# Causal masking of the transposed scores in block 0 attention moved from TensorE mask matmuls to a GpSimd select on the exponentials

A Trainium2 kernel in raw Bass, reviewed for correctness before it was run.

## The reference

~~~python
import numpy as np
import jax
import jax.numpy as jnp
def _softmax(x, axis=-1):
    return jax.nn.softmax(x, axis=axis)
def _gelu(x):
    return jax.nn.gelu(x, approximate=True)
def _silu(x):
    return jax.nn.silu(x)
def _sigmoid(x):
    return jax.nn.sigmoid(x)
def _layernorm(x, axis=-1, eps=1e-05):
    m = jnp.mean(x, axis=axis, keepdims=True)
    v = jnp.var(x, axis=axis, keepdims=True)
    return (x - m) / jnp.sqrt(v + eps)
def _scatter_add(tgt, idx, src, axis=0):
    return tgt.at[idx].add(src)
def _segment_sum(src, seg, n):
    return jax.ops.segment_sum(src, seg, n)
kernel_name = 'mk_adaln_d2_jaxref_r8_8c9f8e'
def setup_inputs(seed: int=0):
    np.random.seed(seed)
    _w = jnp.asarray
    def _L0_attn_setup():
        import jax, jax.numpy as jnp
        import numpy as np
        N_EMBD = 128
        N_HEAD = 16
        HEAD_DIM = N_EMBD // N_HEAD
        LATENT_DIM = N_EMBD // 2
        B, T = (4, 256)
        key = jax.random.key(seed)
        ks = jax.random.split(key, 5)
        def init(k, fan_in, fan_out):
            bound = 1.0 / np.sqrt(fan_in)
            return jax.random.uniform(k, (fan_in, fan_out), jnp.float32, -bound, bound)
        return {'x': jax.random.normal(ks[0], (B, T, N_EMBD), jnp.float32), 'Wc_down': init(ks[1], N_EMBD, LATENT_DIM), 'Wq_up': init(ks[2], LATENT_DIM, N_EMBD), 'Wkv_up': init(ks[3], LATENT_DIM, 2 * HEAD_DIM), 'Wc_proj': init(ks[4], N_EMBD, N_EMBD)}
    _L0_attn_in = _L0_attn_setup()
    def _L0_ffn_setup():
        import jax, jax.numpy as jnp
        import numpy as np
        from math import ceil
        CAPACITY_FACTOR = 2.0
        MIN_CAPACITY = 4
        key = jax.random.key(seed)
        ks = jax.random.split(key, 4)
        B, S, D, Di, E = (4, 256, 128, 512, 8)
        x = jax.random.normal(ks[0], (B, S, D), dtype=jnp.float32)
        Wr = jax.random.normal(ks[1], (D, E), dtype=jnp.float32) * D ** (-0.5)
        W1 = jax.random.normal(ks[2], (E, D, Di), dtype=jnp.float32) * D ** (-0.5)
        b1 = jnp.zeros((E, Di), dtype=jnp.float32)
        W2 = jax.random.normal(ks[3], (E, Di, D), dtype=jnp.float32) * Di ** (-0.5)
        b2 = jnp.zeros((E, D), dtype=jnp.float32)
        return {'x': x, 'Wr': Wr, 'W1': W1, 'b1': b1, 'W2': W2, 'b2': b2}
    _L0_ffn_in = _L0_ffn_setup()
    _L0_c = _w((lambda *s: np.random.randn(*s).astype(np.float32) * 0.05)(8, 128))
    _L0_wmod = _w((lambda *s: np.random.randn(*s).astype(np.float32) * 0.05)(128, 6 * 128) * 128 ** (-0.5))
    def _L1_attn_setup():
        import jax, jax.numpy as jnp
        import numpy as np
        NUM_HEADS = 16
        D_MODEL = 128
        HEAD_DIM = D_MODEL // NUM_HEADS
        WINDOW = 64
        SCALE = 8.0 / HEAD_DIM
        LN_EPS = 1e-05
        def _layernorm(t, gamma, beta):
            mu = jnp.mean(t, axis=-1, keepdims=True)
            var = jnp.var(t, axis=-1, keepdims=True)
            return (t - mu) * jax.lax.rsqrt(var + LN_EPS) * gamma + beta
        key = jax.random.key(seed)
        ks = jax.random.split(key, 4)
        x = jax.random.normal(ks[0], (4, 1024, D_MODEL), dtype=jnp.float32)
        W_qkv = jax.random.normal(ks[1], (D_MODEL, 3 * D_MODEL), dtype=jnp.float32) * D_MODEL ** (-0.5)
        ln_gamma = jnp.ones((HEAD_DIM,), dtype=jnp.float32)
        ln_beta = jnp.zeros((HEAD_DIM,), dtype=jnp.float32)
        W_proj = jax.random.normal(ks[2], (D_MODEL, D_MODEL), dtype=jnp.float32) * D_MODEL ** (-0.5)
        b_proj = jax.random.normal(ks[3], (D_MODEL,), dtype=jnp.float32) * 0.02
        return {'x': x, 'W_qkv': W_qkv, 'ln_gamma': ln_gamma, 'ln_beta': ln_beta, 'W_proj': W_proj, 'b_proj': b_proj}
    _L1_attn_in = _L1_attn_setup()
    def _L1_ffn_setup():
        import jax, jax.numpy as jnp
        import numpy as np
        DIM = 128
        def _reference_tuple_inner(x, W_r, W_k, W_v, mu_r, mu_k):
            B, T, C = x.shape
            x_prev = jnp.concatenate([jnp.zeros((B, 1, C), x.dtype), x[:, :-1, :]], axis=1)
            xr = mu_r * x + (1.0 - mu_r) * x_prev
            xk = mu_k * x + (1.0 - mu_k) * x_prev
            r = jax.nn.sigmoid(jnp.einsum('btc,dc->btd', xr, W_r))
            k = jnp.einsum('btc,dc->btd', xk, W_k)
            k_act = jnp.square(jax.nn.relu(k))
            out = r * jnp.einsum('btc,dc->btd', k_act, W_v)
            new_state = x[:, -1, :]
            return (out, new_state)
        key = jax.random.key(seed)
        ks = jax.random.split(key, 6)
        B, T, C = (8, 256, DIM)
        x = jax.random.normal(ks[0], (B, T, C), dtype=jnp.float32)
        s = 1.0 / np.sqrt(C)
        W_r = jax.random.uniform(ks[1], (C, C), jnp.float32, -s, s)
        W_k = jax.random.uniform(ks[2], (C, C), jnp.float32, -s, s)
        W_v = jax.random.uniform(ks[3], (C, C), jnp.float32, -s, s)
        mu_r = jax.random.uniform(ks[4], (C,), jnp.float32)
        mu_k = jax.random.uniform(ks[5], (C,), jnp.float32)
        return {'x': x, 'W_r': W_r, 'W_k': W_k, 'W_v': W_v, 'mu_r': mu_r, 'mu_k': mu_k}
    _L1_ffn_in = _L1_ffn_setup()
    _L1_c = _w((lambda *s: np.random.randn(*s).astype(np.float32) * 0.05)(8, 128))
    _L1_wmod = _w((lambda *s: np.random.randn(*s).astype(np.float32) * 0.05)(128, 6 * 128) * 128 ** (-0.5))
    _d = {'L0_attn_x': _L0_attn_in['x'], 'L0_attn_Wc_down': _L0_attn_in['Wc_down'], 'L0_attn_Wq_up': _L0_attn_in['Wq_up'], 'L0_attn_Wkv_up': _L0_attn_in['Wkv_up'], 'L0_attn_Wc_proj': _L0_attn_in['Wc_proj'], 'L0_ffn_Wr': _L0_ffn_in['Wr'], 'L0_ffn_W1': _L0_ffn_in['W1'], 'L0_ffn_b1': _L0_ffn_in['b1'], 'L0_ffn_W2': _L0_ffn_in['W2'], 'L0_ffn_b2': _L0_ffn_in['b2'], 'L0_c': _L0_c, 'L0_wmod': _L0_wmod, 'L1_attn_W_qkv': _L1_attn_in['W_qkv'], 'L1_attn_ln_gamma': _L1_attn_in['ln_gamma'], 'L1_attn_ln_beta': _L1_attn_in['ln_beta'], 'L1_attn_W_proj': _L1_attn_in['W_proj'], 'L1_attn_b_proj': _L1_attn_in['b_proj'], 'L1_ffn_W_r': _L1_ffn_in['W_r'], 'L1_ffn_W_k': _L1_ffn_in['W_k'], 'L1_ffn_W_v': _L1_ffn_in['W_v'], 'L1_ffn_mu_r': _L1_ffn_in['mu_r'], 'L1_ffn_mu_k': _L1_ffn_in['mu_k'], 'L1_c': _L1_c, 'L1_wmod': _L1_wmod}
    _x0 = _d['L0_attn_x']
    _d['L0_attn_x'] = jax.random.normal(jax.random.fold_in(jax.random.key(seed), 1), (8, 512, 128), dtype=_x0.dtype)
    del _x0
    return _d
def reference(L0_attn_x, L0_attn_Wc_down, L0_attn_Wq_up, L0_attn_Wkv_up, L0_attn_Wc_proj, L0_ffn_Wr, L0_ffn_W1, L0_ffn_b1, L0_ffn_W2, L0_ffn_b2, L0_c, L0_wmod, L1_attn_W_qkv, L1_attn_ln_gamma, L1_attn_ln_beta, L1_attn_W_proj, L1_attn_b_proj, L1_ffn_W_r, L1_ffn_W_k, L1_ffn_W_v, L1_ffn_mu_r, L1_ffn_mu_k, L1_c, L1_wmod):
    def _L0_attn_ref(x, Wc_down, Wq_up, Wkv_up, Wc_proj):
        import jax, jax.numpy as jnp
        import numpy as np
        N_EMBD = 128
        N_HEAD = 16
        HEAD_DIM = N_EMBD // N_HEAD
        LATENT_DIM = N_EMBD // 2
        B, T = (4, 256)
        Bsz, Tlen, C = x.shape
        latent = x @ Wc_down
        q = (latent @ Wq_up).reshape(Bsz, Tlen, N_HEAD, HEAD_DIM)
        kv = latent @ Wkv_up
        k, v = (kv[..., :HEAD_DIM], kv[..., HEAD_DIM:])
        scale = 1.0 / np.sqrt(HEAD_DIM)
        att = jnp.einsum('bthd,bsd->bhts', q, k) * scale
        causal = jnp.tril(jnp.ones((Tlen, Tlen), dtype=bool))
        att = jnp.where(causal[None, None], att, -jnp.inf)
        att = jax.nn.softmax(att, axis=-1)
        y = jnp.einsum('bhts,bsd->bthd', att, v).reshape(Bsz, Tlen, C)
        return y @ Wc_proj
    def _L0_ffn_ref(x, Wr, W1, b1, W2, b2):
        import jax, jax.numpy as jnp
        import numpy as np
        from math import ceil
        CAPACITY_FACTOR = 2.0
        MIN_CAPACITY = 4
        B, S, D = x.shape
        E = Wr.shape[1]
        N = B * S
        k = max(MIN_CAPACITY, ceil(N * CAPACITY_FACTOR / E))
        xt = x.reshape(N, D)
        scores = jax.nn.softmax(xt @ Wr, axis=-1)
        G, idx = jax.lax.top_k(scores.T, k)
        X_in = xt[idx]
        h = jax.nn.gelu(jnp.einsum('ekd,edh->ekh', X_in, W1) + b1[:, None, :], approximate=False)
        X_e = jnp.einsum('ekh,ehd->ekd', h, W2) + b2[:, None, :]
        contrib = (G[..., None] * X_e).reshape(E * k, D)
        out = jnp.zeros((N, D), dtype=x.dtype).at[idx.reshape(-1)].add(contrib)
        return out.reshape(B, S, D)
    def _L1_attn_ref(x, W_qkv, ln_gamma, ln_beta, W_proj, b_proj):
        import jax, jax.numpy as jnp
        import numpy as np
        NUM_HEADS = 16
        D_MODEL = 128
        HEAD_DIM = D_MODEL // NUM_HEADS
        WINDOW = 64
        SCALE = 8.0 / HEAD_DIM
        LN_EPS = 1e-05
        def _layernorm(t, gamma, beta):
            mu = jnp.mean(t, axis=-1, keepdims=True)
            var = jnp.var(t, axis=-1, keepdims=True)
            return (t - mu) * jax.lax.rsqrt(var + LN_EPS) * gamma + beta
        B, N, C = x.shape
        nw = N // WINDOW
        xw = x.reshape(B * nw, WINDOW, C)
        qkv = (xw @ W_qkv).reshape(B * nw, WINDOW, 3, NUM_HEADS, HEAD_DIM)
        q, k, v = (qkv[:, :, 0], qkv[:, :, 1], qkv[:, :, 2])
        q = _layernorm(q, ln_gamma, ln_beta)
        k = _layernorm(k, ln_gamma, ln_beta)
        attn = jnp.einsum('bqhd,bkhd->bhqk', q * SCALE, k)
        attn = jax.nn.softmax(attn, axis=-1)
        out = jnp.einsum('bhqk,bkhd->bqhd', attn, v).reshape(B * nw, WINDOW, C)
        out = out @ W_proj + b_proj
        return out.reshape(B, N, C)
    def _L1_ffn_ref(x, W_r, W_k, W_v, mu_r, mu_k):
        import jax, jax.numpy as jnp
        import numpy as np
        DIM = 128
        def _reference_tuple_inner(x, W_r, W_k, W_v, mu_r, mu_k):
            B, T, C = x.shape
            x_prev = jnp.concatenate([jnp.zeros((B, 1, C), x.dtype), x[:, :-1, :]], axis=1)
            xr = mu_r * x + (1.0 - mu_r) * x_prev
            xk = mu_k * x + (1.0 - mu_k) * x_prev
            r = jax.nn.sigmoid(jnp.einsum('btc,dc->btd', xr, W_r))
            k = jnp.einsum('btc,dc->btd', xk, W_k)
            k_act = jnp.square(jax.nn.relu(k))
            out = r * jnp.einsum('btc,dc->btd', k_act, W_v)
            new_state = x[:, -1, :]
            return (out, new_state)
        return _reference_tuple_inner(x, W_r, W_k, W_v, mu_r, mu_k)[0]
    x = L0_attn_x
    mod = (_silu(L0_c) @ L0_wmod).reshape(L0_c.shape[0], 6, 1, -1)
    sa, ca, ga, sb, cb, gb = (mod[:, 0], mod[:, 1], mod[:, 2], mod[:, 3], mod[:, 4], mod[:, 5])
    ga = (2 * (ga >= 0) - 1) * jnp.maximum(jnp.abs(ga), 0.25)
    gb = (2 * (gb >= 0) - 1) * jnp.maximum(jnp.abs(gb), 0.25)
    h = _layernorm(x, axis=-1) * (1 + ca) + sa
    x = x + ga * _L0_attn_ref(h, L0_attn_Wc_down, L0_attn_Wq_up, L0_attn_Wkv_up, L0_attn_Wc_proj)
    h = _layernorm(x, axis=-1) * (1 + cb) + sb
    x = x + gb * _L0_ffn_ref(h, L0_ffn_Wr, L0_ffn_W1, L0_ffn_b1, L0_ffn_W2, L0_ffn_b2)
    mod = (_silu(L1_c) @ L1_wmod).reshape(L1_c.shape[0], 6, 1, -1)
    sa, ca, ga, sb, cb, gb = (mod[:, 0], mod[:, 1], mod[:, 2], mod[:, 3], mod[:, 4], mod[:, 5])
    ga = (2 * (ga >= 0) - 1) * jnp.maximum(jnp.abs(ga), 0.25)
    gb = (2 * (gb >= 0) - 1) * jnp.maximum(jnp.abs(gb), 0.25)
    h = _layernorm(x, axis=-1) * (1 + ca) + sa
    x = x + ga * _L1_attn_ref(h, L1_attn_W_qkv, L1_attn_ln_gamma, L1_attn_ln_beta, L1_attn_W_proj, L1_attn_b_proj)
    h = _layernorm(x, axis=-1) * (1 + cb) + sb
    x = x + gb * _L1_ffn_ref(h, L1_ffn_W_r, L1_ffn_W_k, L1_ffn_W_v, L1_ffn_mu_r, L1_ffn_mu_k)
    return x
_drawn_inputs = setup_inputs
def setup_inputs(seed=0):
    import zlib
    import numpy as np
    out = dict(_drawn_inputs(seed))
    spreads = {'L0_ffn_b1': (0.0, 2.0),
     'L0_ffn_b2': (0.0, 2.0),
     'L1_attn_ln_gamma': (1.0, 0.6),
     'L1_attn_ln_beta': (0.0, 2.0)}
    factors = {'L0_attn_Wc_down': 8.0,
     'L0_attn_Wq_up': 8.0,
     'L0_attn_Wkv_up': 8.0,
     'L0_attn_Wc_proj': 8.0,
     'L1_attn_b_proj': 200.0,
     'L1_ffn_W_r': 8.0,
     'L1_ffn_W_k': 2.997,
     'L1_ffn_W_v': 2.763,
     'L1_ffn_mu_r': 8.0,
     'L1_ffn_mu_k': 4.669,
     'L0_ffn_Wr': 8.0,
     'L0_ffn_W1': 8.0,
     'L0_ffn_W2': 8.0,
     'L1_attn_W_qkv': 8.0,
     'L1_attn_W_proj': 8.0}
    for name, (base, spread) in spreads.items():
        noise = np.random.default_rng([zlib.crc32(name.encode()), seed]).standard_normal(out[name].shape)
        drawn = base * np.exp(spread * noise) if base else spread * noise
        out[name] = jnp.asarray(drawn.astype(out[name].dtype))
    for name, factor in factors.items():
        out[name] = (out[name] * factor).astype(out[name].dtype)
    return out
~~~

## The kernel before

This version passed the check below.

Parts that the change does not touch are left out, as marked.

~~~python
from contextlib import ExitStack
import concourse.bass as bass
from concourse import mybir
F32 = mybir.dt.float32
BF16 = mybir.dt.bfloat16
I32 = mybir.dt.int32
ALU = mybir.AluOpType
ACT = mybir.ActivationFunctionType
AX_X = mybir.AxisListType.X
P = 128
NB, T, D = 8, 512, 128
NT = T // P
NTILE = NB * NT
NH, DH = 16, 8
LAT = 64
NE, DI = 8, 512
CAP = 1024
NC_DI = DI // P
NS = CAP // P
ROW = D + NE
EPS = 1e-5
BIG = 1.0e30
PARTS = 3
NPR = PARTS * PARTS * DH
KR = 96
KM = KR + PARTS
QB = 3
NSTEP = 10
STEPS = [(g, i) for g in range(NT) for i in range(g + 1)]
W1WIN = 64
DIGITS = 15
UNROLL = 5
NCH = 6
# ... lines 34 to 39 left out
GROUPS = max_groups()
NGRP = len(GROUPS)
HEAD_STEPS, BODY_STEPS = 1, 8
SLOTS = 4
# ... lines 44 to 56 left out
PLACES = spread_groups()
CHUNKS = [[k for x in range(SLOTS) for k in PLACES[s, x]] for s in range(NSTEP)]
# ... lines 59 to 72 left out
LEAD, TAIL = 2, 1
MIDDLE = 2
LB = NB - 1
MISC_LAST = {3: [("h2", LB - 2)], 4: [("lg", LB - 2)], 6: [("pj", LB - 1)], 8: [("h2", LB - 1)], 9: [("lg", LB - 1)]}
# ... lines 77 to 80 left out
def misc_order():
    return [u for n in range(-LEAD, NB + TAIL) for s in range(NSTEP) for u in misc_at(n, s)]
TILES = ((0, NT - 1), (NT - 1, NT))
def build(nc, ins, out):
# ... lines 85 to 87 left out
def program(nc, ctx, ins, out):
    def sb(name, shape, dt=F32):
        return ctx.enter_context(nc.sbuf_tensor(name, shape, dt))
    def sem(name):
        return ctx.enter_context(nc.semaphore(name))
    mid = ExitStack()
    a0 = ExitStack()
    def sbm(name, shape, dt=F32):
        return mid.enter_context(nc.sbuf_tensor(name, shape, dt))
    def sb0(name, shape, dt=F32):
        return a0.enter_context(nc.sbuf_tensor(name, shape, dt))
    def dram(name, shape, dt):
        return nc.dram_tensor(name, shape, dt, kind="Internal").ap()
# ... lines 101 to 109 left out
    bank = [a0.enter_context(nc.psum_tensor(f"bank{i}", [P, 512], F32)) for i in range(4)]
    ps_s = [a0.enter_context(nc.psum_tensor(f"ps_s{i}", [P, 1024], F32)) for i in range(2)]
    ps_mx, ps_y, ps_misc = bank[0:2], bank[2], bank[3]
    X = sb("X", [P, NTILE, D])
    ident = sb("ident", [P, P])
    identb = sb("identb", [P, P], BF16)
    maskT = sb("maskT", [P, P], BF16)
    neghalf = sb("neghalf", [P, NT])
    onehot = sb("onehot", [NB, NB, P])
# ... lines 119 to 123 left out
    WT = sb("WT", [P, 3, D])
    GG = sb("GG", [P, NB, D])
    WPG = sb("WPG", [P, NB, D])
    WVG = sb("WVG", [P, NB, D])
    BPG = sb("BPG", [P, NB, D])
    m1 = sb("m1", [P, 2])
    gmean = sb("gmean", [P, 2 * NH])
    w_qkv = sb("w_qkv", [P, 3 * D])
    w_proj = sb("w_proj", [P, D])
    b_proj = sb("b_proj", [P, D])
    w_cm = sb("w_cm", [P, 3, D])
    mu = sb("mu", [P, 2])
    gamma = sb("gamma", [P, 1])
    beta = sb("beta", [P, 1])
    SC = sbm("SC", [P, NE, NTILE])
    w1 = sbm("w1", [P, NE, DI])
    w2 = sbm("w2", [P, NE, NC_DI, D])
    b1T = sbm("b1T", [P, NE, NC_DI])
    maskX = sb0("maskX", [P, P], BF16)
    cT = sb0("cT", [P, 2, NB])
    sT_e = sb0("sT_e", [P, 2, NB])
    siluT = sb0("siluT", [P, 2, NB])
    wmod = sb0("wmod", [P, 2, NCH * D])
    gtmp = sb0("gtmp", [NB, 2, 2, D])
    w_down = sb0("w_down", [P, LAT])
    w_q = sb0("w_q", [LAT, D])
    w_kv = sb0("w_kv", [LAT, 2 * DH])
    w_cp = sb0("w_cp", [P, D])
    w_r = sb0("w_r", [P, NE])
    Q = [sb0(f"Q{i}", [P, NH, T], BF16) for i in range(QB)]
    K = [sb0(f"K{i}", [P, T], BF16) for i in range(QB)]
    VE = [sb0(f"VE{i}", [P, NT, 32]) for i in range(QB)]
    PR = [sb0(f"PR{i}", [P, 4, 512]) for i in range(2)]
    MX = [sb0(f"MX{i}", [P, 64]) for i in range(2)]
# ... lines 158 to 185 left out
    h2T = sb0("h2T", [P, T])
    lgm = sb0("lgm", [P, NT])
    lge = sb0("lge", [P, NT, NE])
    lgx = sb0("lgx", [P, NT, NE])
    lgs = sb0("lgs", [P, NT])
    lgr = sb0("lgr", [P, NT])
    s_x = [sem("x_loaded0"), sem("x_loaded1"), sem("x_loaded_rest")]
    s_w, s_wqkv, s_wrest = sem("weights_loaded"), sem("qkv_weights_loaded"), sem("other_weights_loaded")
    s_eye, s_modT = sem("masks_ready"), sem("mod_columns_done")
    s_qz = sem("queries_cleared")
    s_lw = sem("late_weights_loaded")
    s_phase = sem("phase_done")
    s_downT, s_downT_cp, s_fold, s_fold_cp = (sem("w_down_transposed"), sem("w_down_copied"), sem("w_folded"),
                                              sem("w_fold_copied"))
    s_mod_e, s_silu, s_modps, s_modR = sem("mod_exp"), sem("silu_ready"), sem("mod_ps_full"), sem("mod_rows_done")
    names = ["sT_full", "exp_done", "pv_done", "mx_full", "red_done", "misc_full", "misc_free",
             "mv_rdy", "xn_rdy", "q1_rdy", "q2_rdy", "q3_rdy", "k1_rdy", "k2_rdy", "k3_rdy",
             "m_rdy", "y_ev", "rc_rdy", "yn_rdy", "wg_rdy", "mv2_rdy", "xn2_rdy", "h2_rdy", "lgx_rdy", "tab_rdy"]
    S = {n: sem("a0_" + n) for n in names}
    dnames = ["q_st0", "q_st1", "k_st0", "k_st1", "q_in0", "q_in1", "m_st", "m_in0", "m_in1", "y_st0", "y_st1",
              "yt_in", "lc_in", "r_st", "rl_in", "h_st", "tab_st", "cb_st", "cb_in0", "cb_in1"]
    DS = {n: sem("a0_" + n) for n in dnames}
    s_dve, s_pool = sem("dve_chain"), sem("pool_chain")
    tl_pe, tl_dve, tl_rs = sem("a0_last_pe"), sem("a0_last_dve"), sem("a0_last_rstd")
    tab7 = BPG[:, :, :].rearrange("p b d -> p (b d)")[:, 0:NT * ROW].rearrange("p (i f) -> p i f", f=ROW)
    SCh = WPG[:, 0:2, :].rearrange("p h (e x) -> p h e x", x=P // NE)
    hT7 = GG[:, 0:NT, :].rearrange("p i d -> p (i d)")
    upper, upm, group = WVG[:, 0, :], WVG[:, 1, :], WVG[:, 2, :]
    yrows = xn
    first_weights = [(cT[:, 0, :], ins["L0_c"].rearrange("b d -> d b")), (cT[:, 1, :], ins["L1_c"].rearrange("b d -> d b")),
                     (wmod[:, 0, :], ins["L0_wmod"])]
# ... lines 217 to 242 left out
    def tensor_part(pe):
# ... lines 244 to 254 left out
        def modulation():
# ... lines 256 to 259 left out
            for l in range(2):
                for h in range(2):
                    last = nc.tensor.matmul(ps_s[l][0:NB, h * 512:h * 512 + 384], siluT[:, l, :],
                                            wmod[:, l, h * 384:(h + 1) * 384], start=True, stop=True)
            last.then_inc(s_modps, 1)
        def acquire(u):
            if M0.index[u] >= 1:
                pe.wait_ge(S["misc_free"], M0.index[u])
        def scores_T(b, s, half):
            g, i = STEPS[s]
            if b == 0 and s == 0 and half == 0:
                pe.wait_ge(s_modR, 2)
            if s == 0 and half == 0:
                pe.wait_ge(DS[f"m_in{b % 2}"], 48 * (b // 2 + 1))
            t2 = 2 * (NSTEP * b + s) + half
            if t2 >= 2:
                pe.wait_ge(S["exp_done"], t2 - 1)
            for hh in range(2):
                hg = 2 * half + hh
                last = nc.tensor.matmul(ps_s[half][:, 512 * hh:512 * hh + 512], K[b % QB][0:KM, P * i:P * i + P],
                                        Q[b % QB][0:KM, 4 * hg:4 * hg + 4, P * g:P * g + P],
                                        start=True, stop=(i < g), skip_group_check=(i == g))
            if i == g:
                for c in range(2):
                    part = ps_s[half][:, 512 * c:512 * c + 512].rearrange("p (h q) -> p h q", q=P)
                    eye = bc(identb[64 * c:64 * c + 64, 64 * c:64 * c + 64].unsqueeze(1), [64, 4, 64])
                    for turn in range(2):
                        o = 64 * (c ^ turn)
                        last = nc.tensor.matmul(part[:, :, o:o + 64], (maskT, maskX)[turn][64 * c:64 * c + 64, :], eye,
                                                start=False, stop=(turn == 1), tile_position=(64 * c, 0),
                                                skip_group_check=True)
            last.then_inc(S["sT_full"], 1)
        def values(t, part):
            b, s = divmod(t, NSTEP)
            g, i = STEPS[s]
            if part == 1:
                return
            pe.wait_ge(S["exp_done"], 2 * t + 2)
            if s == 0:
                pe.wait_ge(S["misc_free"], M0.full(("v", b)))
            if i == 0 and NT * b + g >= 1:
                pe.wait_ge(S["y_ev"], NT * b + g)
            for j in range(4):
                last = nc.tensor.matmul(ps_y[32 * j:32 * j + 32, :], VE[b % QB][:, i, :], PR[t % 2][:, j, :],
                                        start=(i == 0), stop=(i == g), tile_position=(0, 32 * j))
            last.then_inc(S["pv_done"], 1)
        def maxima(n, groups):
            for o, k in groups:
                b = n + o
                if not 0 <= b < NB:
                    continue
                g, hs = GROUPS[k]
                G = NGRP * b + k
                w = P * (g + 1)
                if k == 0:
                    pe.wait_ge(DS[f"q_in{b % 2}"], 96 * (b // 2 + 1))
                if G >= 2:
                    pe.wait_ge(S["red_done"], G - 1)
                for x, h in enumerate(hs):
                    nc.tensor.matmul(ps_mx[G % 2][:, x * w:(x + 1) * w], Q[b % QB][0:KR, h, P * g:P * g + P],
                                     K[b % QB][0:KR, 0:w], start=(x == 0), stop=False, skip_group_check=True)
                diag = ps_mx[G % 2][:, 0:len(hs) * w].rearrange("p (x w) -> p x w", w=w)[:, :, w - P:w]
                nc.tensor.matmul(diag, identb[:, :], bc(maskT[:, :].unsqueeze(1), [P, len(hs), P]),
                                 start=False, stop=True, skip_group_check=True).then_inc(S["mx_full"], 1)
        def misc(kind, b):
            acquire((kind, b))
# ... lines 326 to 332 left out
            elif kind == "k":
                pe.wait_ge(S["misc_free"], M0.full(("hT", b)))
                if b == 0:
                    pe.wait_ge(s_fold_cp, 1)
                for i in range(NT):
                    last = nc.tensor.matmul(m[32 * i:32 * i + DH, 0:P], w_fold[:, D:D + DH], hT[:, P * i:P * i + P],
                                            start=True, stop=True, tile_position=(0, 32 * i))
            elif kind == "v":
                for i in range(NT):
                    last = nc.tensor.matmul(m[:, DH * i:DH * i + DH], hT[:, P * i:P * i + P],
                                            w_fold[:, D + DH:D + 2 * DH], start=True, stop=True)
            elif kind == "m":
                pe.wait_ge(S["red_done"], NGRP * (b + 1))
                last = nc.tensor.transpose(m[0:64, 0:P], MX[b % 2][:, :], ident[:, :])
            elif kind == "pj":
# ... lines 348 to 356 left out
            elif kind == "lg":
                for i in range(NT):
                    last = nc.tensor.matmul(m[:, NE * i:NE * i + NE], h2T[:, P * i:P * i + P], w_r[:, :],
                                            start=True, stop=True)
            last.then_inc(S["misc_full"], 1)
        def last_rows_T(g, bank_):
            pe.wait_ge(S["y_ev"], NT * LB + g + 1)
            if g == 0:
                pe.wait_ge(S["red_done"], NGRP * NB)
            elif g < NT - 1:
                pe.wait_ge(tl_dve, g)
            else:
                pe.wait_ge(S["misc_free"], M0.full(("lg", LB - 1)))
            for l in range(4):
                last = nc.tensor.transpose(bank_[:, P * l:P * l + P], ysb[g % 2][:, P * l:P * l + P], ident[:, :])
# ... lines 372 to 428 left out
    def scalar_part(act):
# ... lines 430 to 435 left out
        def full(u):
            act.wait_ge(S["misc_full"], M0.full(u))
        def misc(kind, b):
            m = ps_misc
            if kind == "hT":
# ... lines 441 to 443 left out
                nc.scalar.activation(hT[:, :], m[:, :], ACT.Identity, bias=modT[:, 0, 0, b:b + 1],
                                     scale=modT[:, 0, 1, b:b + 1]).then_inc(S["misc_free"], 1)
            elif kind == "q":
                full((kind, b))
# ... lines 448 to 455 left out
            elif kind == "h2" and b < LB - 2:
                full((kind, b))
                if b >= 1:
                    act.wait_ge(DS["h_st"], 16 * b)
                nc.scalar.activation(h2T[:, :], m[:, :], ACT.Copy).then_inc(S["misc_free"], 1)
        def y_out(Y):
            b, g = divmod(Y, NT)
            act.wait_ge(S["pv_done"], NSTEP * b + STEPS.index((g, g)) + 1)
            if Y - 2 >= NT * LB:
                act.wait_ge(tl_pe, Y - 2 - NT * LB + 1)
# ... lines 466 to 468 left out
        for n in range(-LEAD, NB + TAIL):
            for s in range(NSTEP):
                t = NSTEP * n + s
                if 0 <= n < NB:
                    for half in range(2):
                        act.wait_ge(S["sT_full"], 2 * t + half + 1)
                        if t >= 2:
                            act.wait_ge(S["pv_done"], t - 1)
                        nc.scalar.activation(PR[t % 2][:, 2 * half:2 * half + 2, :],
                                             ps_s[half][:, :].rearrange("p (a f) -> p a f", a=2), ACT.Exp,
                                             scale=DH ** -0.5).then_inc(S["exp_done"], 1)
                if 0 <= t - 1 < NSTEP * NB:
                    b, ps = divmod(t - 1, NSTEP)
# ... lines 482 to 486 left out
                if (s == 8 and 0 <= n - 2 < LB - 2) or (n, s) in ((LB, 5), (NB, 0)):
                    b = n - 2
                    act.wait_ge(S["misc_free"], M0.full(("lg", b)))
                    nc.scalar.activation(lgx[:, :, :], lge[:, :, :], ACT.Exp).then_inc(S["lgx_rdy"], 1)
        for (lo, hi), done in zip(TILES, (10, 15)):
# ... lines 492 to 494 left out
    def vector_part(dve):
# ... lines 496 to 535 left out
        def full(u):
            dve.wait_ge(S["misc_full"], M0.full(u))
        def free(u):
            dve.wait_ge(S["misc_free"], M0.full(u))
        def norm_stats(src, st, m_, rdy):
            for i in range(NT):
# ... lines 542 to 546 left out
        def misc(kind, b):
            m = ps_misc
            if kind == "q":
                dve.wait_ge(S["q1_rdy"], b + 1)
                if b >= 1:
                    dve.wait_ge(S["q3_rdy"], b)
                nc.vector.tensor_tensor(qr[:, :], m[:, :], qs[:, 0, :], ALU.subtract).then_inc(S["misc_free"], 1)
                free((kind, b))
                nc.vector.tensor_copy(qs[:, 1, :], qr[:, :]).then_inc(S["q2_rdy"], 1)
            elif kind == "k":
                dve.wait_ge(S["k1_rdy"], b + 1)
                if b >= 1:
                    dve.wait_ge(S["k3_rdy"], b)
                nc.vector.tensor_tensor(kr[:, :], m[:, 0:P], ks[:, 0, :], ALU.subtract).then_inc(S["misc_free"], 1)
                free((kind, b))
                nc.vector.tensor_copy(ks[:, 1, :], kr[:, :]).then_inc(S["k2_rdy"], 1)
            elif kind == "v":
                full((kind, b))
                nc.vector.tensor_copy(VE[b % QB][:, :, 0:DH],
                                      m[:, 0:NT * DH].rearrange("p (i d) -> p i d", d=DH)).then_inc(S["misc_free"], 1)
            elif kind == "m":
                full((kind, b))
                if b >= 1:
                    dve.wait_ge(DS["m_st"], 16 * b)
                lk(nc.vector.tensor_copy(ms[:, 0, :], m[0:64, 0:P]))
                nc.vector.tensor_tensor(mr[:, :], m[0:64, 0:P], ms[:, 0, :], ALU.subtract).then_inc(S["misc_free"], 1)
                free((kind, b))
                lk(nc.vector.tensor_copy(ms[:, 1, :], mr[:, :]))
                nc.vector.tensor_tensor(ms[:, 2, :], mr[:, :], ms[:, 1, :], ALU.subtract).then_inc(S["m_rdy"], 1)
            elif kind == "pj":
                full((kind, b))
                nc.vector.tensor_tensor(X[:, NT * b:NT * b + NT, :], X[:, NT * b:NT * b + NT, :],
                                        m[:, :].rearrange("p (i d) -> p i d", i=NT), ALU.add).then_inc(S["misc_free"], 1)
            elif kind == "lg":
                full((kind, b))
# ... lines 582 to 585 left out
                nc.vector.tensor_tensor(lge[:, :, :], lg, bc(lgm[:, :].unsqueeze(2), [P, NT, NE]),
                                        ALU.subtract).then_inc(S["misc_free"], 1)
            elif kind == "h2" and b >= LB - 2:
                full((kind, b))
                dve.wait_ge(DS["h_st"], 16 * b)
                nc.vector.tensor_copy(h2T[:, :], m[:, :]).then_inc(S["misc_free"], 1)
        def gates(b, lo, hi, out_):
            dve.wait_ge(S["lgx_rdy"], b + 1 + (b == LB and lo > 0))
# ... lines 594 to 613 left out
        def last_rows(g, bank_, done):
# ... lines 615 to 618 left out
            nc.vector.tensor_tensor(yrows[:, g, :].rearrange("p (j l d) -> p l j d", j=4, l=4), v4[:, :, :, 0:DH],
                                    bc(r4.unsqueeze(3), [P, 4, 4, DH]), ALU.mult).then_inc(tl_dve, 1)
        def last_copy(dst, bank_, k, done):
            lo, hi = TILES[k]
# ... lines 623 to 652 left out
        for n in range(-LEAD, NB + TAIL):
            for s in range(NSTEP):
                for o, k in CHUNKS[s]:
                    b = n + o
                    if 0 <= b < NB:
                        g, hs = GROUPS[k]
                        G = NGRP * b + k
                        w = P * (g + 1)
                        dve.wait_ge(S["mx_full"], G + 1)
                        if k == 0 and b >= 2:
                            dve.wait_ge(S["misc_full"], M0.full(("m", b - 2)))
                        c = NH * g + hs[0]
                        nc.vector.tensor_reduce(MX[b % 2][:, c:c + len(hs)],
                                                ps_mx[G % 2][:, 0:len(hs) * w].rearrange("p (x w) -> p x w", w=w),
                                                AX_X, ALU.max).then_inc(S["red_done"], 1)
                b = n + 2
                if 0 <= b < NB and s == 0:
# ... lines 670 to 674 left out
                if 0 <= b < LB - 1 and s == 0:
                    dve.wait_ge(S["misc_free"], M0.full(("pj", b)))
                    if b >= 1:
                        dve.wait_ge(S["xn2_rdy"], b)
# ... lines 679 to 694 left out
                if n == LB and s == 6:
                    b = LB - 1
                    dve.wait_ge(S["misc_free"], M0.full(("pj", b)))
                    dve.wait_ge(S["xn2_rdy"], b)
                    norm_stats(X[:, NT * b:NT * b + NT, :], stat2, mv2, S["mv2_rdy"])
# ... lines 700 to 705 left out
                    dve.wait_ge(DS["tab_st"], 16 * b)
                    dve.wait_ge(S["misc_full"], M0.full(("h2", b - 1)))
                    shifted(b, 0, NT, tab).then_inc(S["h2_rdy"], 1)
                if n == LB and s == 8:
# ... lines 710 to 713 left out
                if n == NB and s == 0:
                    gates(LB - 1, 0, NT, tab).then_inc(S["tab_rdy"], 1)
                    last_h(0)
                    last_rows(3, ps_misc, 6)
                    dve.wait_ge(S["misc_full"], M0.full(("lg", LB - 1)))
                    last_copy(hT7, ps_mx[1], 0, 7)
                    last_copy(hT, ps_misc, 1, 8)
# ... lines 721 to 731 left out
                if 0 <= b < LB - 2 and s == 9:
                    gates(b, 0, NT, tab).then_inc(S["tab_rdy"], 1)
        barrier(dve, 1)
    def gpsimd_part(pool):
        def lk(ins):
            link(pool, s_pool, ins)
        lk(nc.gpsimd.memset(ident[:, :], 0.0))
        lk(nc.gpsimd.affine_select(out=ident[:, :], in_=ident[:, :], compare_op=ALU.not_equal, fill=1.0, base=0,
                                   pattern=[[-1, P]], channel_multiplier=1))
        lk(nc.gpsimd.memset(identb[:, :], 0.0))
        lk(nc.gpsimd.affine_select(out=identb[:, :], in_=identb[:, :], compare_op=ALU.not_equal, fill=1.0, base=0,
                                   pattern=[[-1, P]], channel_multiplier=1))
        lk(nc.gpsimd.memset(maskT[:, :], 0.0))
        lk(nc.gpsimd.affine_select(out=maskT[:, :], in_=maskT[:, :], compare_op=ALU.is_ge, fill=-BIG, base=0,
                                   pattern=[[-1, P]], channel_multiplier=1))
        lk(nc.gpsimd.memset(maskX[:, :], 0.0))
        for base, step, fill in ((-64, -1, -BIG), (-64, 0, 0.0), (64, -1, -BIG)):
            lk(nc.gpsimd.affine_select(out=maskX[:, :], in_=maskX[:, :], compare_op=ALU.is_ge, fill=fill, base=base,
                                       pattern=[[step, P]], channel_multiplier=1))
        nc.gpsimd.drain().then_inc(s_eye, 1)
        def clear(q):
            return nc.gpsimd.memset(q[:, :, :].rearrange("r h q -> r (h q)").bitcast(F32), 0.0)
        def norm_apply(dst, src, m_, r_, rdy):
            for i in range(NT):
                last = nc.gpsimd.tensor_scalar(dst[:, i, :], src[:, i, :], m_[:, i, 0:1], r_[:, i:i + 1],
                                               ALU.subtract, ALU.mult)
            last.then_inc(rdy, 1)
        def router_tables():
            nc.gpsimd.memset(biti[:, DIGITS, :], 0)
            for r in range(DIGITS):
                place = 1 << (2 * (DIGITS - 1 - r))
                for k in range(3):
                    nc.gpsimd.memset(biti[:, r, k:k + 1], (k + 1) * place)
                nc.gpsimd.memset(bitf[:, r:r + 1], float(place))
            lk(nc.gpsimd.memset(upper, 1.0))
            lk(nc.gpsimd.affine_select(out=upper, in_=upper, compare_op=ALU.is_ge, fill=0.0, base=-1,
                                       pattern=[[1, P]], channel_multiplier=-1))
            lk(nc.gpsimd.memset(upm, 0.0))
            lk(nc.gpsimd.affine_select(out=upm, in_=upm, compare_op=ALU.is_ge, fill=-1.0, base=-1,
                                       pattern=[[1, P]], channel_multiplier=-1))
            lk(nc.gpsimd.memset(group, 1.0))
            NG = P // NE
            gv = group.rearrange("p (a b) -> p a b", b=NG)
            lk(nc.gpsimd.affine_select(out=gv, in_=gv, compare_op=ALU.is_ge, fill=0.0, base=0,
                                       pattern=[[-NG, NE], [0, NG]], channel_multiplier=1))
            lk(nc.gpsimd.affine_select(out=gv, in_=gv, compare_op=ALU.is_ge, fill=0.0, base=NG - 1,
                                       pattern=[[NG, NE], [0, NG]], channel_multiplier=-1))
        for n in range(-LEAD, NB + TAIL):
            for s in range(NSTEP):
                b = n + 2
                if 0 <= b < NB and s == 0:
                    pool.wait_ge(S["mv_rdy"], b + 1)
                    lk(nc.gpsimd.tensor_scalar(ve[:, :], mv[b % 2][:, :, 1], EPS, None, ALU.add))
                    lk(nc.gpsimd.tensor_tensor(rs[b % 2][:, :], ve[:, :], neghalf[:, :], ALU.pow))
                    if b >= 1:
                        pool.wait_ge(S["misc_full"], M0.full(("hT", b - 1)))
                    norm_apply(xn, X[:, NT * b:NT * b + NT, :], mv[b % 2], rs[b % 2], S["xn_rdy"])
                    if b == 0:
                        lk(nc.gpsimd.memset(onehot[:, :, :], 0.0))
                        lk(nc.gpsimd.affine_select(out=onehot[:, :, :], in_=onehot[:, :, :], compare_op=ALU.not_equal, fill=1.0,
                                                   base=0, pattern=[[-1, NB], [0, P]], channel_multiplier=1))
                        clear(Q[0])
                if 0 <= b < NB and s == 3:
                    pool.wait_ge(S["k2_rdy"], b + 1)
                    nc.gpsimd.tensor_tensor(ks[:, 2, :], kr[:, :], ks[:, 1, :], ALU.subtract).then_inc(S["k3_rdy"], 1)
# ... lines 797 to 810 left out
                if 0 <= b < LB - 1 and s == 3:
                    pool.wait_ge(S["xn2_rdy"], b + 1)
                    pool.wait_ge(DS[f"cb_in{b % 2}"], 16 * (b // 2 + 1))
                    if b >= 1:
                        pool.wait_ge(DS["tab_st"], 16 * b)
                        pool.wait_ge(S["misc_full"], M0.full(("h2", b - 1)))
                    h = tab[:, :, 0:D]
                    lk(nc.gpsimd.tensor_tensor(h, xn2[:, :, :], bc(cb[b % 2][:, 2:3, :], [P, NT, D]), ALU.mult))
# ... lines 819 to 821 left out
                if 0 <= b < LB and s == 6:
                    pool.wait_ge(DS["yt_in"], 16 * (b + 1))
                    pool.wait_ge(DS["rl_in"], 16 * (b + 1))
                    if b >= 1:
                        pool.wait_ge(S["misc_full"], M0.full(("pj", b - 1)))
                    nc.gpsimd.tensor_tensor(yn[:, :], yt[:, :], rl[:, :], ALU.mult).then_inc(S["yn_rdy"], 1)
                if n == 1 and s == 7:
# ... lines 829 to 838 left out
    def sync_part(sp):
# ... lines 840 to 859 left out
        for n in range(-LEAD, NB + TAIL):
            for s in range(NSTEP):
                t = NSTEP * n + s
                if 0 <= t - 1 < NSTEP * NB:
                    b, ps = divmod(t - 1, NSTEP)
# ... lines 865 to 936 left out
                if (s == 7 and 0 <= n - 2 < LB - 2) or (n, s) in ((LB, 4), (NB, 0)):
                    b = n - 2
                    sp.wait_ge(S["misc_free"], M0.full(("h2", b)))
                    sp.dma_start(d_hT[:, T * b:T * b + T], h2T[:, :]).then_inc(DS["h_st"], 16)
                if 0 <= n < NB and s == 9:
                    for dst, src in late_weights[n::NB]:
                        sp.dma_start(dst, src, allow_slow_non_contiguous=True).then_inc(s_lw, 16)
                    if n == 0:
                        sp.dma_start(d_acc.rearrange("(i p) d -> p i d", p=P),
                                     bc(zrow[:, :].unsqueeze(1), [P, NTILE, D])).then_inc(s_lw, 16)
                b = n - 2
                if 0 <= b < LB and s == 9:
# ... lines 949 to 1013 left out
def moe(nc, ctx, g):
    ph = ExitStack()
    def sb(name, shape, dt=F32):
        return ph.enter_context(nc.sbuf_tensor(name, shape, dt))
    def sem(name):
        return ctx.enter_context(nc.semaphore(name))
    def bc(ap, shape):
        return ap.to_broadcast(shape)
    NG = P // NE
    NR = NE - 1
    ITS = (0, 0, 0, 1, 2, 3, 4, 5, 6, 7, 0)
    CHUNK_OF = {it: c for c, it in enumerate(it for it, e in enumerate(ITS) if e == 0)}
    IT_OF = [ITS.index(rx + 1) for rx in range(NR)]
    LOOP = 3
    AHEAD = 2
    GATE = 2 * NS
    ST = sb("ST", [P, 2 * P])
# ... lines 1031 to 1044 left out
    TH = sb("TH", [P, NE])
# ... lines 1046 to 1058 left out
    A = sb("A", [P, NE, NTILE, 2 * NS], BF16)
    R = [sb(f"R{i}", [P, NTILE, P], BF16) for i in range(2)]
# ... lines 1061 to 1064 left out
    OT = [sb(f"OT{i}", [P, 512]) for i in range(2)]
    XG = [sb(f"XG{i}", [P, NS, ROW]) for i in range(4)]
    XT = [sb(f"XT{i}", [P, CAP]) for i in range(2)]
    H = [sb(f"H{i}", [P, NC_DI, 512]) for i in range(2)]
    Y = [sb(f"Y{i}", [P, NS, D]) for i in range(2)]
    XD = [y[:, :, :].rearrange("p k d -> p (k d)") for y in Y] + [sb(f"XD{i}", [P, CAP])[:, :] for i in range(2)]
    YD = sb("YD", [P, NTILE * P])
# ... lines 1072 to 1079 left out
    ps_x = [ph.enter_context(nc.psum_tensor(f"ps_x{i}", [P, 512], F32)) for i in range(2)]
    ps_h = [ph.enter_context(nc.psum_tensor(f"ps_h{i}", [P, 512], F32)) for i in range(2)]
    ps_o = [ph.enter_context(nc.psum_tensor(f"ps_o{i}", [P, 512], F32)) for i in range(2)]
    ps_l = ph.enter_context(nc.psum_tensor("ps_l", [P, 512], F32))
    ps_r = ph.enter_context(nc.psum_tensor("ps_r", [P, 512], F32))
# ... lines 1085 to 1087 left out
    SCORES_T, THRESHOLDS, ABOVE, EQUAL, IOTAS, RANKS = range(1, 7)
    THR_ROWS, IS_ABOVE, IS_EQUAL, NEEDED, SELECTED = range(1, 6)
# ... lines 1090 to 1138 left out
    def vector_part(dve):
        def lk(ins):
            link(dve, s_dve, ins)
        V = nc.vector
# ... lines 1143 to 1174 left out
        full3 = [P, NE, NTILE]
        V.tensor_tensor(gt[:, :, :], g.SC[:, :, :], bc(TH[:, :].unsqueeze(2), full3), ALU.is_gt).then_inc(r_sel, 1)
        V.tensor_tensor(eq[:, :, :], g.SC[:, :, :], bc(TH[:, :].unsqueeze(2), full3), ALU.is_equal).then_inc(r_sel, 1)
        dve.wait_ge(r_ps, ABOVE)
        lk(V.tensor_reduce(need[:, :], ps_r[:, 256:512].rearrange("p (e t) -> p e t", t=NTILE), AX_X, ALU.add))
# ... lines 1180 to 1205 left out
        def onehot(rx):
# ... lines 1207 to 1209 left out
            V.tensor_tensor(R[rx % 2][:, :, :], bc(ps_r[:, 0:P].unsqueeze(1), [P, NTILE, P]),
                            bc(slotf[:, rx + 1, :].unsqueeze(2), [P, NTILE, P]), ALU.is_equal).then_inc(R_rdy, 1)
        def index(rx):
            dve.wait_ge(l_ps, rx + 1)
# ... lines 1214 to 1262 left out
    def tensor_part(pe):
        T_ = nc.tensor
# ... lines 1265 to 1462 left out
NU = 2 * NT
HU = NH // 2
DV = DH + 1
SB = 3
LAG = 2
RSQRT_MAGIC = float(0x5F3759DF)
# ... lines 1469 to 1472 left out
LAST = NB - 1
END = NU * LAST
# ... lines 1475 to 1481 left out
TILES_OF = {"": (0, NT), "A": (0, 2), "B": (2, NT)}
LATE = ["yT", "pj", "xn2", "gT", "ck", "ka2", "cr", "kv", "xo"]
LATE_AT = {"A": (8, 9, 12, 15, 17, 18, 19, 21, 21), "B": (12, 13, 15, 18, 20, 21, 22, 23, 23)}
PART_AT = {(kind + x, LAST): END + u for x in LATE_AT for kind, u in zip(LATE, LATE_AT[x])}
MISC_ORDER = ["kT", "qT", "qk0", "qk1", "qk2", "qk3", "gT", "ck", "yT", "n0", "n1", "n2", "n3", "kv", "cr", "pj", "hT"]
# ... lines 1487 to 1511 left out
DVE_HEADS, ACT_HEADS = (0, 1, 2, 3, 4), (5, 6, 7)
def block1(nc, ctx, g, out):
    ph = ExitStack()
    def sb(name, shape, dt=F32):
        return ph.enter_context(nc.sbuf_tensor(name, shape, dt))
    def sem(name):
        return ctx.enter_context(nc.semaphore(name))
# ... lines 1519 to 1524 left out
    KB = [sb(f"KB{i}", [P, HU, T]) for i in range(2)]
    QT = [sb(f"QT{i}", [P, T]) for i in range(2)]
    KT = sb("KT", [P, T])
# ... lines 1528 to 1531 left out
    VF = [sb(f"VF{i}", [P, NT * HU * 2 * 2 * DV + 32]) for i in range(3)]
    VB = [v[:, 0:NT * HU * 2 * 2 * DV].rearrange("p (i a w x) -> p i a w x", i=NT, a=HU, w=2) for v in VF]
# ... lines 1534 to 1540 left out
    QK = [sb(f"QK{i}", [P, NT, 2 * D]) for i in range(2)]
# ... lines 1542 to 1545 left out
    QKN = sb("QKN", [P, NT, 2 * D])
    mxs = [sb(f"mxs{i}", [P, HU]) for i in range(2)]
    SU = [sb(f"SU{i}", [P, 512]) for i in range(3)]
    PB = [sb(f"PB{i}", [P, 512]) for i in range(3)]
    PT = [sb(f"PT{i}", [P, 512]) for i in range(2)]
    rcp = sb("rcp", [P, 2, NH])
    YN = sb("YN", [P, NT, D])
# ... lines 1553 to 1558 left out
    GT = [sb(f"GT{i}", [P, T + 1]) for i in range(2)]
    WM = sb("WM", [P, 2, 2, D])
    KA = sb("KA", [P, T])
    KA2 = sb("KA2", [P, T])
    RT = sb("RT", [P, T])
    OU = sb("OU", [P, NT, D])
    ps = [ph.enter_context(nc.psum_tensor(f"b1ps{i}", [P, 512], F32)) for i in range(8)]
# ... lines 1566 to 1570 left out
    S = {n: sem("b1_" + n) for n in names}
# ... lines 1572 to 1575 left out
    M = Misc([x for U in SLOTS1 for x in AT1[U]], 3)
# ... lines 1577 to 1586 left out
    def full(eng, u):
        eng.wait_ge(S[f"misc_full{M.bank(u)}"], M.full(u))
    def free(u):
        return S[f"misc_free{M.bank(u)}"]
    def evacuated(eng, u):
        eng.wait_ge(free(u), M.full(u))
    def rows(b, lo=0, hi=NT):
        return X[:, NT * b + lo:NT * b + hi, :]
    def turn(b, x):
        return b + 1 + (x == "B")
    def norm_stats(lk, src, st, m_, rdy, n=NT):
        V = nc.vector
# ... lines 1599 to 1614 left out
    def first_rows(dve):
        V = nc.vector
# ... lines 1617 to 1622 left out
    def first_root(pool):
        G = nc.gpsimd
# ... lines 1625 to 1634 left out
    def tensor_part(pe):
        T_ = nc.tensor
        def misc(kind, b):
# ... lines 1638 to 1675 left out
            elif kind == "gT":
                pe.wait_ge(S["xn2"], turn(b, x))
                for i in range(lo, hi):
                    last = T_.transpose(m[:, P * i:P * i + P], xn2[:, i, :], ident[:, :])
# ... lines 1680 to 1699 left out
            elif kind == "kv":
                pe.wait_ge(S["ka2"], turn(b, x))
                for i in range(lo, hi):
                    last = T_.matmul(m[:, P * i:P * i + P], KA2[:, P * i:P * i + P], WVG[:, b, :], start=True, stop=True)
            last.then_inc(S[f"misc_full{M.bank(u)}"], 1)
        def scores(U):
            b, u = divmod(U, NU)
# ... lines 1707 to 1754 left out
    def scalar_part(act):
        A_ = nc.scalar
        A_.activation(KB[1][:, :, :].rearrange("p h (a d) -> p (h a) d", d=D), bc(g.zrow[:, :].unsqueeze(1), [P, HU * T // D, D]),
                      ACT.Copy).then_inc(S["kz"], 1)
        def misc(kind, b):
# ... lines 1760 to 1818 left out
            elif kind == "ck":
                full(act, u)
                if b >= 1:
                    act.wait_ge(S["ka2"], turn(b, x) - 1)
                A_.activation(KA[:, c0:c1], m[:, c0:c1], ACT.Relu).then_inc(free(u), 1)
            elif kind == "cr":
# ... lines 1825 to 1828 left out
        for U in SLOTS1:
            W = U - LAG
# ... lines 1831 to 1852 left out
    def vector_part(dve):
        V = nc.vector
# ... lines 1855 to 1897 left out
        for U in SLOTS1:
# ... lines 1899 to 1974 left out
            for b, x in late1("xn2", U):
                if mixed_late(b):
                    lo, hi = TILES_OF[x]
                    dve.wait_ge(S["rs2"], turn(b, x) - LAST + 1)
                    if x != "B":
                        full(dve, ("gT", b - 1))
# ... lines 1981 to 1994 left out
    def gpsimd_part(pool):
        G = nc.gpsimd
# ... lines 1997 to 2021 left out
        for U in SLOTS1:
# ... lines 2023 to 2047 left out
            for b, x in late1("xn2", U):
                pool.wait_ge(S["mv2"], turn(b, x))
                if mixed_late(b):
                    if b == LAST:
# ... lines 2052 to 2060 left out
    def sync_part(sp):
        ov = out.rearrange("b (i p) d -> b p i d", p=P)
        for U in SLOTS1:
# ... lines 2064 to 2077 left out
            for b, x in late1("xo", U):
                lo, hi = TILES_OF[x]
                sp.wait_ge(S["xo"], turn(b, x))
                sp.dma_start(ov[b][:, lo:hi, :], rows(b, lo, hi)).then_inc(o_st, 16)
        sp.wait_ge(o_st, 16 * (NB + 1))
    ph.close()
    return tensor_part, scalar_part, vector_part, gpsimd_part, sync_part
_INS = ["L0_attn_x", "L0_attn_Wc_down", "L0_attn_Wq_up", "L0_attn_Wkv_up", "L0_attn_Wc_proj", "L0_ffn_Wr", "L0_ffn_W1",
# ... lines 2086 to 2088 left out
def kernel(**inputs):
# ... lines 2090 to 2094 left out
    for name in _INS:
        a = np.ascontiguousarray(inputs[name])
        arrays[name] = a
        aps[name] = nc.dram_tensor(name, a.shape, mybir.dt.from_np(a.dtype), kind="ExternalInput").ap()
    out = nc.dram_tensor("y", (NB, T, D), F32, kind="ExternalOutput").ap()
# ... lines 2100 to 2103 left out
~~~

## The change

The diagonal score tiles no longer receive extra matmuls that add a large negative mask in PSUM, and `maskX` is dropped. ScalarE exponentiates the raw diagonal tile. GpSimd then zeroes the entries whose key lies after the query with an in-place `affine_select` on `PR`. A new semaphore, `causal`, holds back the value matmuls of diagonal steps until the select is done, which takes work off TensorE.

~~~diff
--- before.py
+++ after.py
@@ -138,9 +138,8 @@
     SC = sbm("SC", [P, NE, NTILE])
     w1 = sbm("w1", [P, NE, DI])
     w2 = sbm("w2", [P, NE, NC_DI, D])
     b1T = sbm("b1T", [P, NE, NC_DI])
-    maskX = sb0("maskX", [P, P], BF16)
     cT = sb0("cT", [P, 2, NB])
     sT_e = sb0("sT_e", [P, 2, NB])
     siluT = sb0("siluT", [P, 2, NB])
     wmod = sb0("wmod", [P, 2, NCH * D])
@@ -197,9 +196,9 @@
     s_phase = sem("phase_done")
     s_downT, s_downT_cp, s_fold, s_fold_cp = (sem("w_down_transposed"), sem("w_down_copied"), sem("w_folded"),
                                               sem("w_fold_copied"))
     s_mod_e, s_silu, s_modps, s_modR = sem("mod_exp"), sem("silu_ready"), sem("mod_ps_full"), sem("mod_rows_done")
-    names = ["sT_full", "exp_done", "pv_done", "mx_full", "red_done", "misc_full", "misc_free",
+    names = ["sT_full", "exp_done", "causal", "pv_done", "mx_full", "red_done", "misc_full", "misc_free",
              "mv_rdy", "xn_rdy", "q1_rdy", "q2_rdy", "q3_rdy", "k1_rdy", "k2_rdy", "k3_rdy",
              "m_rdy", "y_ev", "rc_rdy", "yn_rdy", "wg_rdy", "mv2_rdy", "xn2_rdy", "h2_rdy", "lgx_rdy", "tab_rdy"]
     S = {n: sem("a0_" + n) for n in names}
     dnames = ["q_st0", "q_st1", "k_st0", "k_st1", "q_in0", "q_in1", "m_st", "m_in0", "m_in1", "y_st0", "y_st1",
@@ -277,25 +276,18 @@
             for hh in range(2):
                 hg = 2 * half + hh
                 last = nc.tensor.matmul(ps_s[half][:, 512 * hh:512 * hh + 512], K[b % QB][0:KM, P * i:P * i + P],
                                         Q[b % QB][0:KM, 4 * hg:4 * hg + 4, P * g:P * g + P],
-                                        start=True, stop=(i < g), skip_group_check=(i == g))
-            if i == g:
-                for c in range(2):
-                    part = ps_s[half][:, 512 * c:512 * c + 512].rearrange("p (h q) -> p h q", q=P)
-                    eye = bc(identb[64 * c:64 * c + 64, 64 * c:64 * c + 64].unsqueeze(1), [64, 4, 64])
-                    for turn in range(2):
-                        o = 64 * (c ^ turn)
-                        last = nc.tensor.matmul(part[:, :, o:o + 64], (maskT, maskX)[turn][64 * c:64 * c + 64, :], eye,
-                                                start=False, stop=(turn == 1), tile_position=(64 * c, 0),
-                                                skip_group_check=True)
+                                        start=True, stop=True)
             last.then_inc(S["sT_full"], 1)
         def values(t, part):
             b, s = divmod(t, NSTEP)
             g, i = STEPS[s]
             if part == 1:
                 return
             pe.wait_ge(S["exp_done"], 2 * t + 2)
+            if i == g:
+                pe.wait_ge(S["causal"], 2 * (NT * b + g) + 2)
             if s == 0:
                 pe.wait_ge(S["misc_free"], M0.full(("v", b)))
             if i == 0 and NT * b + g >= 1:
                 pe.wait_ge(S["y_ev"], NT * b + g)
@@ -743,12 +735,8 @@
                                    pattern=[[-1, P]], channel_multiplier=1))
         lk(nc.gpsimd.memset(maskT[:, :], 0.0))
         lk(nc.gpsimd.affine_select(out=maskT[:, :], in_=maskT[:, :], compare_op=ALU.is_ge, fill=-BIG, base=0,
                                    pattern=[[-1, P]], channel_multiplier=1))
-        lk(nc.gpsimd.memset(maskX[:, :], 0.0))
-        for base, step, fill in ((-64, -1, -BIG), (-64, 0, 0.0), (64, -1, -BIG)):
-            lk(nc.gpsimd.affine_select(out=maskX[:, :], in_=maskX[:, :], compare_op=ALU.is_ge, fill=fill, base=base,
-                                       pattern=[[step, P]], channel_multiplier=1))
         nc.gpsimd.drain().then_inc(s_eye, 1)
         def clear(q):
             return nc.gpsimd.memset(q[:, :, :].rearrange("r h q -> r (h q)").bitcast(F32), 0.0)
         def norm_apply(dst, src, m_, r_, rdy):
@@ -775,10 +763,18 @@
             lk(nc.gpsimd.affine_select(out=gv, in_=gv, compare_op=ALU.is_ge, fill=0.0, base=0,
                                        pattern=[[-NG, NE], [0, NG]], channel_multiplier=1))
             lk(nc.gpsimd.affine_select(out=gv, in_=gv, compare_op=ALU.is_ge, fill=0.0, base=NG - 1,
                                        pattern=[[NG, NE], [0, NG]], channel_multiplier=-1))
+        def causal(t):
+            for half in range(2):
+                part = PR[t % 2][:, 2 * half:2 * half + 2, :].rearrange("p a (h q) -> p (a h) q", q=P)
+                pool.wait_ge(S["exp_done"], 2 * t + half + 1)
+                nc.gpsimd.affine_select(out=part, in_=part, compare_op=ALU.is_ge, fill=0.0, base=0,
+                                        pattern=[[0, 8], [1, P]], channel_multiplier=-1).then_inc(S["causal"], 1)
         for n in range(-LEAD, NB + TAIL):
             for s in range(NSTEP):
+                if 0 <= n < NB and STEPS[s][0] == STEPS[s][1]:
+                    causal(NSTEP * n + s)
                 b = n + 2
                 if 0 <= b < NB and s == 0:
                     pool.wait_ge(S["mv_rdy"], b + 1)
                     lk(nc.gpsimd.tensor_scalar(ve[:, :], mv[b % 2][:, :, 1], EPS, None, ALU.add))
~~~

## The check

The check is the build for the chip, then a run in the instruction-level simulator with its race detector on. The run must end, and the outputs must be finite and agree with the reference within bounds. The ways it can end:

A. it passes
B. a data race: two accesses to the same memory (SBUF, PSUM or DRAM) that nothing orders, a PSUM bank conflict among them
C. a semaphore race: a wait that different increments can meet, or an increment or clear that is not ordered with a wait and can change what the wait sees
D. deadlock or hang: instructions wait on each other for ever, whether the build finds the cycle, the simulator stops, or the run times out
E. NaN or inf turns up in an output or on the way
F. wrong values: finite, but they differ from the reference by more than the check allows
G. a read of memory that was never written or still holds another tile's data, or an access out of bounds
H. the build refuses the kernel: no space, an operand or instruction that the hardware rules do not allow, or a check of the builder such as low-precision accumulation
I. the chip stops the program with an error

## The review, before the run

**Ordering on `PR`.** ScalarE writes each half and raises `exp_done`. The pool waits `2 * t + half + 1`, which is exactly that half's increment. It then rewrites the same half in place and raises `causal`. TensorE reads after `exp_done >= 2t+2` and, on diagonals, `causal >= 2 * (NT * b + g) + 2`. The next exp into the same buffer waits `pv_done >= t - 1`, so the values of t-2 are done, and those had already waited for the pool. No unordered pair was found.

**Counts.** The diagonal steps are s = 0, 2, 5, 9, four per batch in order g = 0..3. Each gives two increments, so step (b, g) ends at 2(4b+g)+2, matching the wait. The total is 64, all from one engine. No clear and no second incrementer is visible.

**Indices.** `pattern=[[0, 8], [1, P]]` with `channel_multiplier=-1` gives q − p. Partition p is the key, because K is the stationary operand, so q ≥ p is kept. The two 512-wide rows split into eight heads of 128 and merge cleanly. Off-diagonal tiles need no mask.

**PSUM.** Each score matmul is now a complete group in its own bank, `start=True, stop=True`. The pool touches only SBUF. `maskT` is still built and still used by `maxima`. `maskX` has no remaining use in the code shown.

**Deadlock.** The pool now waits for exp(n, s) before its other work of slot (n, s). A cycle through this wait needs exp(n, s) to depend, directly or through other engines, on pool output of that slot or a later one. The visible pool products of slots 0, 3 and 6 appear to feed later transposes, matmuls and DMAs. The TensorE slot order is not shown, so a small doubt remains.

**Build.** There is one more semaphore, less SBUF, and an instruction form already used in the file.

**Numerics: the least trusted place.** The row maximum subtracted inside the scores (rows `KR:KM`) comes from `maxima`. That function still adds `maskT` to the diagonal block, so it is the maximum over allowed keys only. Previously the forbidden entries carried −1e30 and exp gave 0. Now exp sees `score − causal max` for forbidden keys too, and nothing bounds that from above.

The magnitude follows from the inputs:
- `Wc_down`, `Wq_up` and `Wkv_up` are all multiplied by 8.
- With h near unit variance, the latent variance is 64/3 ≈ 21.3.
- The variance of q and of k is then 21.3·64/3 ≈ 455.
- A dot product over eight dimensions has a spread near 1290, or about 455 after `scale=DH ** -0.5`.

Take query 0 in tile g = 0. Its maximum is its single score with key 0. The other 127 keys differ from that by about 640 in spread, so roughly 44% exceed +88.7, where fp32 exp overflows. Early queries of the first diagonal tile of every batch and head do the same, and later rows do so less often. `ACT.Exp` therefore writes +inf into `PR` at step t = 0.

The select then replaces those entries by 0.0. If it is a true select, the values fed to TensorE are finite and the final answer is right; a multiplying form would give NaN. Either way inf appears in an instruction's output on the way, and a simulator that requires finite results stops at the first exp. The ScalarE activation-LUT page promises no finite ceiling for exp, and sends +Inf to +Inf. No clamp such as a `min` with 0 stands before the exp.

The repair would be to keep the mask before the exp, or to clamp the shifted score at 0 first; allowed entries are at most about 0.

Chances: A 15%, B 2%, C 1%, D 4%, E 74%, F 2%, G 0.5%, H 1%, I 0.5%.

Forecast: E

## The result

The version produced NaN or inf.

~~~text
NonfiniteError: dt.float32@ps_s0_set:[[1024, 128], [1, 1024]]_acted has 3174 nonfinite elements, 2.42156982421875%
~~~

## Why

The fault is the removal of the additive mask ahead of the exponential, while the subtracted row maximum still leaves out the forbidden keys.

In the old `scores_T`, each diagonal step (`i == g`) added `maskT` and `maskX` products to the scores in PSUM. A key later than its query carried −1e30 into `ACT.Exp` and came out as 0. The new version keeps only the score matmuls, now `start=True, stop=True`, so the raw score reaches the exponential.

The maximum comes from `maxima`, which is unchanged. It still adds `maskT` to the diagonal block with `nc.tensor.matmul(diag, identb[:, :], bc(maskT[:, :].unsqueeze(1), [P, len(hs), P]),`, so `MX` holds the maximum over allowed keys only. The copies into `Q` are left out of the listing. `KM = KR + PARTS`, the three parts in `ms` and the wait on `m_in` before the scores indicate that this maximum is subtracted inside the score matmul.

For an allowed key the exponent is at most about 0. For a forbidden key it is `score − causal max`, which nothing bounds from above. With the weights multiplied by 8, scaled scores spread over several hundred, and fp32 exp overflows above about 88.7.

The message fits this. It names `ps_s0` with 128 partitions and 1024 columns, marked `_acted`, the shape of the `ACT.Exp` call on `ps_s[0]`. The figure 3174 is 2.4216% of 131072.

In `scalar_part` the first such call is n = 0, s = 0, half = 0. That is the diagonal step g = i = 0 with eight heads. If the scores of one query against different keys are treated as exchangeable, a forbidden key beats all r+1 allowed keys of query r with chance 1/(r+2). The sum of (127−r)/(r+2) for r = 0..127 is about 445 per head, or about 3560 for eight heads. Requiring a margin of 88.7 lowers this somewhat, and 3174 was found. The same sum for the g = 1 diagonal gives about 390, so the count points to a g = 0 tile.

The select in `causal(t)` cannot help. It waits on `exp_done`, so it runs after the nonfinite values have been written to `PR`.

No repaired version is shown. The smallest repair the code suggests is to restore the `if i == g:` block in `scores_T`, `maskX` and its construction, and the old `stop` and `skip_group_check` arguments. Taking out the `causal` select and semaphore as well gives back the earlier version, which passed. Restoring the mask and keeping the select is not run. The mask should cure the fault because the exponential's input is then about −1e30 at every forbidden entry, as in the earlier version. Clamping the shifted score at 0 before the exp, and keeping the select, should also cure it; not run.

Two tempting moves are not repairs. The GpSimd select cannot simply go ahead of the exp, because the PSUM page of the Trainium skill says GpSimd has no access to PSUM. Dropping the mask from `maxima` would bound every exponent, but an early query's allowed keys could then all underflow and leave a zero denominator; not run.

The `causal` counts, the wait in `values` and the select's pattern play no part in the message.

Not settled: whether the final output would have been right, since the run stopped before the select's effect could be seen, and whether anything else in the new version fails later. The batch and step are inferred from code order and the count; the message does not print them.

## On a chip

Nothing shown settles this. If the chip's exp gives infinity or a large finite value there and `affine_select` truly replaces elements, the forbidden entries become 0 before TensorE reads them and no harm follows. The ScalarE activation-LUT page gives exp of +Inf as +Inf but does not say what a large finite input yields, and no shown text says how the select treats an infinite input.

## The review in hindsight

The review was right, in letter and in cause. The deciding step was to ask what the subtracted maximum covers: "That function still adds `maskT` to the diagonal block, so it is the maximum over allowed keys only." It then sized the gap from the input factors and noted that `ACT.Exp` writes before the select can run.

It also separated the two questions that matter: whether the final values could still be right, and whether a nonfinite value appears on the way. The run answered only the second.

Its prediction that the first exp stops the run at t = 0 fits the tool's count, though the message does not print the step. It gave a 44% overflow rate for query 0 and did not total the tile. Summing over the queries would have predicted a few thousand elements for one half, close to the 3174 reported.

## What to carry to other kernels

When a mask moves from before an exponential to after it, check which entries the subtracted maximum covers. A maximum taken over allowed entries puts no bound on the exponent of a forbidden one, and the overflow is written before any later select can remove it. Size the gap with the real input scales, and remember that a check on nonfinite values can stop at an intermediate result even where the final output might be right.
